# A change to a kernel

A Trainium2 kernel in raw Bass. Each change is traced through the code before it is run; then its result is given, and at the end why.

## The inputs

From the reference program:

~~~python
kernel_name = 'mk_seq_preln_d1_jaxref_r2_746ca2'
~~~

The reference program's inputs, by name, type and shape:

~~~text
L0_attn_x: float32 [8, 1024, 512]
L0_attn_w_qkv: float32 [512, 1536]
L0_attn_wo: float32 [512, 512]
L0_attn_lambda_q1: float32 [32]
L0_attn_lambda_q2: float32 [32]
L0_attn_lambda_k1: float32 [32]
L0_attn_lambda_k2: float32 [32]
L0_attn_norm_w: float32 [16, 32]
L0_ffn_fast_b: float32 [16, 16]
L0_ffn_w_fc: float32 [2048, 512]
L0_ffn_w_proj: float32 [512, 2048]
L0_ffn_u: float32 [2048, 16]
L0_ffn_v: float32 [16, 512]
L0_ffn_gate: float32 []
~~~

## The kernel

This version passes the check below. Parts that the changes do not touch are left out, as marked.

~~~python
import numpy as np
import concourse.bass as bass
from concourse import mybir
from contextlib import ExitStack
F32 = mybir.dt.float32
FR = mybir.dt.float32r
BF16 = mybir.dt.bfloat16
I32 = mybir.dt.int32
ALU = mybir.AluOpType
ACT = mybir.ActivationFunctionType
AX = mybir.AxisListType
B, S, E, H, HD = 8, 1024, 512, 16, 32
HID, RANK = 2048, 16
NP = H // 2
SCALE = float(1.0 / np.sqrt(np.float32(HD)))
LAMBDA_INIT = 0.8
RING = 2
NPB = 4
LAG = 2
SAFE = 32.0
class Queues:
    ENGINES = ("tensor", "scalar", "vector", "gpsimd", "sync")
    def __init__(self, nc, ctx):
        self.nc, self.ctx = nc, ctx
        self.items = {e: [] for e in self.ENGINES}
        self.value = {}
        self.done = {e: self.sem("s_" + e) for e in self.ENGINES[:4]}
    def sem(self, name):
        s = self.ctx.enter_context(self.nc.semaphore(name))
        self.value[name] = 0
        return (name, s)
    def op(self, engine, fn, waits=(), tok=False):
        sem = self.done[engine] if tok else None
        self.items[engine].append((fn, [w for w in waits if w is not None], sem, 1))
        if tok:
            self.value[sem[0]] += 1
            return (sem, self.value[sem[0]])
        return None
    def dma(self, engine, sem, dst, src, waits=(), **how):
        self.items[engine].append((lambda e: e.dma_start(dst, src, **how), [w for w in waits if w is not None], sem, 16))
        self.value[sem[0]] += 16
        return (sem, self.value[sem[0]])
    def expect(self, sem, n):
        self.value[sem[0]] += n
        return (sem, self.value[sem[0]])
    def fence(self, extra=()):
        toks = [self.op(e, lambda eng: eng.drain(), tok=True) for e in self.ENGINES[:4]]
        for e in self.ENGINES:
            self.op(e, None, toks + list(extra))
    def play(self, block):
        at = {"tensor": block.tensor, "scalar": block.scalar, "vector": block.vector, "gpsimd": block.gpsimd,
              "sync": block.sync}
        def body(name):
            def run(eng):
                seen = {}
                for fn, waits, sem, inc in self.items[name]:
                    for (wname, wsem), v in waits:
                        if seen.get(wname, 0) < v:
                            eng.wait_ge(wsem, v)
                            seen[wname] = v
                    if fn is None:
                        continue
                    ins = fn(eng)
                    if sem is not None:
                        ins.then_inc(sem[1], inc)
# ... lines 66 to 68 left out
def build(nc, x, wqkv, wo, lq1, lq2, lk1, lk2, norm_w, fast_b, w_fc, w_proj, u, v, gate, out):
    x2d = nc.dram_tensor("x2_scratch", [B * S, E], F32, kind="Internal").ap()
    qsc = nc.dram_tensor("q_scratch", [2, 4, 8, 3, 16, S], BF16, kind="Internal").ap()
    ksc = nc.dram_tensor("k_scratch", [2, 4, 8, 3, 16, S], BF16, kind="Internal").ap()
    with ExitStack() as top:
        Q = Queues(nc, top)
        op, dma = Q.op, Q.dma
        ps = top.enter_context(nc.psum_tensor("ps", [128, 8, 512], F32))
        def sbuf(ctx, name, shape, dt=F32):
            return ctx.enter_context(nc.sbuf_tensor(name, shape, dt))
# ... lines 79 to 84 left out
        op("scalar", lambda e: (e.preload_act_table_set("natural_log_exp_and_others"), None)[1])
        t_c0 = [op("gpsimd", lambda e: e.memset(ident[:], 0.0), tok=True),
                op("gpsimd", lambda e: e.memset(ind[:], 1.0), tok=True)]
        t_ident = op("gpsimd", lambda e: e.affine_select(out=ident[:], in_=ident[:], compare_op=ALU.not_equal, fill=1.0,
                     base=0, pattern=[[-1, 128]], channel_multiplier=1), [t_c0[0]], tok=True)
        t_i1 = op("gpsimd", lambda e: e.affine_select(out=ind[:], in_=ind[:], compare_op=ALU.is_ge, fill=0.0,
                  base=0, pattern=[[-16, 8]], channel_multiplier=1), [t_c0[1]], tok=True)
        t_ind = op("gpsimd", lambda e: e.affine_select(out=ind[:], in_=ind[:], compare_op=ALU.is_ge, fill=0.0,
                   base=15, pattern=[[16, 8]], channel_multiplier=-1), [t_i1], tok=True)
        t_eps = [op("gpsimd", lambda e: e.memset(eps5, 1e-5), tok=True),
                 op("gpsimd", lambda e: e.memset(eps6, 1e-6), tok=True)]
        s_small = Q.sem("s_small")
        t_gate = dma("sync", s_small, gatec, gate.partition_broadcast(128))
        ln_prev = []
        def layernorm(xin, xout, mv, st6, rs, ln_t, n, waits, put, wout=()):
# ... lines 100 to 103 left out
            def stats(i):
                t.append(op("vector", lambda e: e.bn_stats(st6[:, i, :], xin[:, i, :]), [*waits, *ln_prev], tok=True))
            def gather():
                for i in range(n):
                    a = op("vector", lambda e, i=i: e.bn_aggr(mv[:, i, :], st6[:, i, :]), [t[i]], tok=True)
                t[:] = [a]
            def scale():
                a = t[0]
                l1 = op("scalar", lambda e: e.activation(ln_t[:, 0:n], var, ACT.Ln, bias=eps5), [a] + t_eps, tok=True)
                l2 = op("scalar", lambda e: e.activation(rs[:, 0:n], ln_t[:, 0:n], ACT.Exp, scale=-0.5), [l1], tok=True)
                t[:] = [a, l2]
            def newton():
                a, l2 = t
                c1 = op("vector", lambda e: e.tensor_tensor(h, rs[:, 0:n], rs[:, 0:n], ALU.mult), [l2], tok=True)
                c2 = op("vector", lambda e: e.tensor_scalar(g, var, 1e-5, -0.5, ALU.add, ALU.mult), [a], tok=True)
                c3 = op("vector", lambda e: e.tensor_tensor(h, h, g, ALU.mult), [c1, c2], tok=True)
                c4 = op("vector", lambda e: e.scalar_tensor_tensor(out=rs[:, 8:8 + n], in0=h, scalar=1.5, in1=rs[:, 0:n],
                        op0=ALU.add, op1=ALU.mult), [c3], tok=True)
                t[:] = [c4]
            def apply(i):
                last = op("vector", lambda e: e.tensor_scalar(xout[:, i, :], xin[:, i, :], mv[:, i, 0:1],
                          rs[:, 8 + i:9 + i], ALU.subtract, ALU.mult), [t[0], *wout], tok=True)
                if i == n - 1:
                    ln_prev[:] = [last]
                    put(last)
            return [lambda i=i: stats(i) for i in range(n)] + [gather, scale, newton] + [lambda i=i: apply(i) for i in range(n)]
        with ExitStack() as g1:
# ... lines 131 to 149 left out
            xr = sbuf(g1, "xr", [128, E])
            sqb = sbuf(g1, "sqb", [128, 3, E], BF16)
            indb = sbuf(g1, "indb", [128, 8], BF16)
            blk = sbuf(g1, "blk", [128, 128])
# ... lines 154 to 167 left out
            with ExitStack() as al:
                hml = sbuf(al, "hml", [128, 4, 3, 512], BF16)
                r1 = sbuf(al, "r1", [128, 2, 512])
            with ExitStack() as al:
# ... lines 172 to 176 left out
            def parts(i):
                if i < 4:
                    return [(scf, 4 * i + t, slice(t * 512, t * 512 + 512)) for t in range(4)]
                return [(scp, i - 4, slice(0, 2048))]
            def load_weights(i, waits):
                dst = wf[:, i % 3, :].rearrange("p (t e) -> p t e", t=4) if i < 4 else wf[:, i % 3, :]
                wtok[i] = dma("sync", s_wf[i % 3], dst, wsrc[i], waits)
            def magnitudes(i, waits):
                for sc, col, c in parts(i):
                    abs_tok[i] = op("scalar", lambda e, sc=sc, col=col, c=c: e.activation(
                        ta[:, i % 2, c], wf[:, i % 3, c], ACT.Abs, accum_out=sc[:, 3, col:col + 1]),
                        [wtok[i], *ta_free[i % 2], *waits], tok=True)
            s_w = [Q.sem(f"s_w{k}") for k in range(4)]
            s_wo = Q.sem("s_wo")
            s_x = Q.sem("s_x")
            s_hml = [Q.sem(f"s_hml{i}") for i in range(4)]
            s_ring = [Q.sem(f"s_ring{i}") for i in range(RING)]
            s_mh = Q.sem("s_mh")
# ... lines 195 to 198 left out
            def x_chunk(b, c):
                return x[b, c * 512:(c + 1) * 512, :].rearrange("(t p) e -> p t e", p=128)
            t_x = dma("sync", s_x, xin[:], x_chunk(0, 0))
            wqk = wqkv.rearrange("(k p) n -> p k n", p=128)
            t_w = [dma("sync", s_w[k], wst[:, k, :], wqk[:, k, :]) for k in range(4)]
            for i, l in enumerate((lq1, lk1, lq2, lk2)):
                t_lam = dma("sync", s_small, lam[:, i, :], l.partition_broadcast(128))
            nwr = norm_w.rearrange("(p h) d -> h d p", h=2)
            for i in range(4):
                t_nw = dma("sync", s_small, nw[32 * i:32 * i + 32, :], nwr[i // 2], allow_slow_non_contiguous=True)
            for k in range(4):
                t_wh = op("scalar", lambda e, k=k: e.activation(wqh[:, k, :], wst[:, k, :], ACT.Copy), [t_w[k]], tok=True)
                t_wl = op("vector", lambda e, k=k: e.tensor_tensor(wql[:, k, :], wst[:, k, :], wqh[:, k, :], ALU.subtract),
                          [t_wh], tok=True)
            wos = acc[:, 0, :].rearrange("p (k n) -> p k n", k=4)
            t_w2 = dma("sync", s_wo, wos, wo.rearrange("(k p) n -> p k n", p=128))
            dt_ = small[:, 8:16]
            tl = [op("vector", lambda e, i=i: e.tensor_tensor(lam[:, 2 * i, :], lam[:, 2 * i, :], lam[:, 2 * i + 1, :],
                     ALU.mult), [t_nw], tok=True) for i in range(2)]
            tl = [op("vector", lambda e, i=i: e.tensor_reduce(dt_[:, i:i + 1], lam[:, 2 * i, :], AX.X, ALU.add),
                     [tl[i]], tok=True) for i in range(2)]
            t_le = op("scalar", lambda e: e.activation(dt_[:, 2:4], dt_[:, 0:2], ACT.Exp), tl, tok=True)
            t_ld = op("vector", lambda e: e.tensor_tensor(dt_[:, 4:5], dt_[:, 3:4], dt_[:, 2:3], ALU.subtract), [t_le], tok=True)
            t_lam = op("vector", lambda e: e.tensor_scalar(neglam, dt_[:, 4:5], -LAMBDA_INIT, None, ALU.add), [t_ld], tok=True)
            t_nw = op("vector", lambda e: e.tensor_scalar(nw[:], nw[:], 1.0 - LAMBDA_INIT, None, ALU.mult), [t_nw], tok=True)
            t_indb = op("vector", lambda e: e.tensor_copy(indb[:], ind[:]), [t_ind], tok=True)
            tc = [op("vector", lambda e: e.memset(blk[:], 0.0), tok=True),
                  op("vector", lambda e: e.memset(ones[:], 1.0), tok=True),
                  op("vector", lambda e: e.memset(mx[:], 0.0), tok=True),
                  op("vector", lambda e: e.memset(kst[96:128, :, :, :], 1.0), tok=True)]
            for i in range(4):
                t_blk = op("vector", lambda e, i=i: e.memset(blk[32 * i:32 * i + 32, 32 * i:32 * i + 32], 1.0), [tc[0]], tok=True)
            t_ones = tc[3]
            bank = {i: [] for i in range(8)}
            p_free = [[t_wl, t_wh] for _ in range(NPB)]
            d1_free = [t_wl, t_wh]
            acc_free = [[], []]
            ring_free = [[] for _ in range(RING)]
            hml_free = [[] for _ in range(4)]
            vt_free = []
            mh_free = []
            r_free = [[], []]
            xr_free = []
            sq_free = []
            ot_free = []
            ot_w = []
            r1_free = [[], []]
            ott_free = []
            sqb_free = [[], [], []]
            xin_free = []
            xt_free = []
            xt_tok = {}
            events = {}
            slot = [0]
            dense = [True]
            def at(delay, fn):
                events.setdefault(slot[0] + delay, []).append(fn)
            def tick():
                if dense[0]:
                    filler()
                for fn in events.pop(slot[0], []):
                    fn()
                slot[0] += 1
            fill = []
            urgent = []
            pairs_in, turned, normed = [0], [0], [0]
            busy = {6: False, 7: False}
            queue = {6: [], 7: []}
            def with_bank(bk, fn):
                if busy[bk]:
                    queue[bk].append(fn)
                else:
                    busy[bk] = True
                    fn(bk)
            def read(bk, toks):
                bank[bk] = toks
                busy[bk] = False
                if queue.get(bk):
                    busy[bk] = True
                    at(1, lambda fn=queue[bk].pop(0): fn(bk))
            def filler():
                if urgent:
                    urgent.pop(0)()
                elif fill:
                    fill.pop(0)()
            reg = {}
            def turn(k, bk, t_ln, early):
                for st in range(4):
                    t = op("tensor", lambda e, st=st: e.transpose(
                        ps[:, bk, st * 128:(st + 1) * 128], xin[:, st, k * 128:(k + 1) * 128], ident[:]),
                        [t_ln, t_ident, *bank[bk]], tok=(st == 3))
                def out():
                    a = op("scalar", lambda e: e.activation(xth[:, k, :], ps[:, bk, :], ACT.Copy), [t, *xt_free], tok=True)
                    d = op("vector", lambda e: e.tensor_tensor(xtl[:, k, :], ps[:, bk, :], xth[:, k, :], ALU.subtract),
                           [a, *xt_free], tok=True)
                    xt_tok[k] = d
                    xin_free[:] = [t]
                    read(bk, [a, d])
                if early:
                    at(1, out)
                else:
                    out()
            def project(dst, mcol, lhs, waits):
                n = 0
                for k in range(4):
                    for w, xx in ((wqh, xth), (wql, xth), (wqh, xtl)):
                        if lhs == "w":
                            f = lambda e, k=k, w=w, xx=xx, n=n: e.matmul(
                                dst, w[:, k, mcol:mcol + 128], xx[:, k, :], start=(n == 0), stop=(n == 11))
                        else:
                            f = lambda e, k=k, w=w, xx=xx, n=n: e.matmul(
                                dst, xx[:, k, lhs * 128:(lhs + 1) * 128], w[:, k, mcol:mcol + 512],
                                start=(n == 0), stop=(n == 11))
                        t = op("tensor", f, [*waits, xt_tok[k]], tok=(n == 11))
                        n += 1
                return t
            mcount = [0]
            vcount = [0]
            def qk_tile(b, c, m):
                i = mcount[0]
                mcount[0] += 1
                bk = i % 4
                t = project(ps[:, bk, :], m * 128, "w", [t_wl, *bank[bk]])
                hb, rb_, qb = i % 4, i % 2, i % 3
                p = ps[:, bk, :]
                h_, m_, l_ = (hml[:, hb, j, :] for j in range(3))
                a = op("scalar", lambda e: e.activation(h_, p, ACT.Copy), [t, *hml_free[hb], *d1_free], tok=True)
                d1 = op("vector", lambda e: e.tensor_tensor(r1[:, rb_, :], p, h_, ALU.subtract), [a, *d1_free, *r1_free[rb_]], tok=True)
                d2 = op("vector", lambda e: e.tensor_copy(m_, r1[:, rb_, :]), [d1], tok=True)
                d3 = op("vector", lambda e: e.tensor_tensor(l_, r1[:, rb_, :], m_, ALU.subtract), [d2], tok=True)
                bank[bk] = [a, d1]
                r1_free[rb_] = [d3]
                g = op("gpsimd", lambda e: e.tensor_tensor(sqb[:, qb, :], h_, h_, ALU.mult), [a, *sqb_free[qb]], tok=True)
                sc = (qsc if m < 4 else ksc)[b % 2, m % 4]
                order = (0, 1, 2) if m < 4 else (2, 1, 0)
                for cc, part in enumerate(order):
                    td = dma("gpsimd", s_hml[hb], sc[:, cc, :, c * 512:(c + 1) * 512], hml[:, hb, part, :], [a, d3])
                hml_free[hb] = [td, g]
                nb = 4
                def norms():
                    tn = op("tensor", lambda e: e.matmul(ps[0:8, nb, :], indb[:], sqb[:, qb, :], start=True, stop=True),
                            [g, t_indb, *bank[nb]], tok=True)
                    dn = op("vector", lambda e: e.tensor_reduce(nmx[0:8, c * 8 + m:c * 8 + m + 1], ps[0:8, nb, :], AX.X,
                            ALU.max), [tn], tok=True)
                    bank[nb] = [dn]
                    sqb_free[qb] = [tn]
                    return dn
                return norms, td
            def v_tile(c, st):
                i = mcount[0]
                mcount[0] += 1
                bk = i % 4
                t = project(ps[:, bk, :], 2 * E, st, [t_wl, *bank[bk]])
                a = op("scalar", lambda e: e.activation(vt[:, c * 4 + st, :], ps[:, bk, :], ACT.Copy),
                       [t, *vt_free], tok=True)
                bank[bk] = [a]
                return t, a
            def flag(t_n):
                a = op("vector", lambda e: e.tensor_tensor(nmx[:, 16:24], nmx[:, 0:8], nmx[:, 8:16], ALU.max), [t_n], tok=True)
                a = op("vector", lambda e: e.tensor_tensor(nmx[:, 24:28], nmx[:, 16:20], nmx[:, 20:24], ALU.mult), [a], tok=True)
                a = op("vector", lambda e: e.tensor_scalar(nmx[:, 28:32], nmx[:, 24:28], (SAFE / SCALE) ** 2, None,
                       ALU.is_gt), [a], tok=True)
                a = op("vector", lambda e: e.tensor_reduce(nmx[:, 32:33], nmx[:, 28:32], AX.X, ALU.max), [a], tok=True)
                t = op("tensor", lambda e: e.matmul(ps[0:1, 4, 0:1], nmx[0:8, 32:33], ones[0:8, 0:1], start=True, stop=True),
                       [a, t_ones, *bank[4]], tok=True)
                d = op("vector", lambda e: e.tensor_copy(fl[:], ps[0:1, 4, 0:1]), [t], tok=True)
                bank[4] = [d]
                z = op("vector", lambda e: e.memset(mh[:], 0.0), mh_free, tok=True)
                mh_free.clear()
                def load(name):
                    def fn(e):
                        reg[name] = e.value_load(fl[0:1, 0:1], min_val=0, max_val=8)
                    return fn
                op("tensor", load("tensor"), [d])
                op("vector", load("vector"), [d])
                return z
            def load_pair(b, q, t_sc):
                r = (b * NP + q) % RING
                tile, s0 = q // 2, 4 * (q % 2)
                w = [*t_sc, *ring_free[r]]
                row = 0
                for n in (3, 2, 1):
                    for dst, sc, c0 in ((qst, qsc, 0), (kst, ksc, 3 - n)):
                        t = dma("sync", s_ring[r], dst[row:row + 16 * n, r, :, :],
                                sc[b % 2, tile, s0:s0 + 4, c0:c0 + n].rearrange("s c d n -> (c d) s n"), w)
                    row += 16 * n
                return t
            def shift_pair(b, q, t_zero, t_stack, t_act):
                r = (b * NP + q) % RING
                base_pe, base_dve = Q.value["s_gpe"], Q.value["s_gdve"]
                spe, sdve = s_gpe[1], s_gdve[1]
                n_pe, n_dve = 33, 36
                prev_mh = list(mh_free)
                before = [*t_act, t_stack] + [w for bk in range(4) for w in bank[bk]]
                def pe(e):
                    with e.If(reg["tensor"] > 0):
                        for (_, ws), v_ in before:
                            e.wait_ge(ws, v_)
                        for i in range(32):
                            sl, st = i // 8, i % 8
                            if i >= 2:
                                e.wait_ge(sdve, base_dve + i - 1)
                            for c in range(2):
                                l = e.matmul(ps[:, 2 * (i % 2) + c, :], qst[0:96, r, sl, st * 128:(st + 1) * 128],
                                             kst[0:96, r, sl, c * 512:(c + 1) * 512], start=True, stop=True)
                            l.then_inc(spe, 1)
                        e.wait_ge(sdve, base_dve + 32)
                        e.transpose(ps[:, 0, 0:128], mx[:], ident[:]).then_inc(spe, 1)
                        e.wait_ge(sdve, base_dve + n_dve)
                    with e.Else():
                        e.sem_inc(spe, n_pe)
                def dve(e):
                    with e.If(reg["vector"] > 0):
                        for (_, ws), v_ in prev_mh:
                            e.wait_ge(ws, v_)
                        for i in range(32):
                            e.wait_ge(spe, base_pe + i + 1)
                            e.tensor_reduce(mx[:, i:i + 1], ps[:, 2 * (i % 2):2 * (i % 2) + 2, :], AX.XY, ALU.max)\
                                .then_inc(sdve, 1)
                        e.wait_ge(spe, base_pe + 33)
                        e.tensor_scalar(mh[:, 0, :], ps[0:32, 0, 0:128], -1.0, None, ALU.mult).then_inc(sdve, 1)
                        e.wait_ge(sdve, base_dve + 33)
                        e.scalar_tensor_tensor(out=mr[:], in0=ps[0:32, 0, 0:128], scalar=-1.0, in1=mh[:, 0, :],
                                               op0=ALU.mult, op1=ALU.subtract).then_inc(sdve, 1)
                        e.wait_ge(sdve, base_dve + 34)
                        e.tensor_copy(mh[:, 1, :], mr[:]).then_inc(sdve, 1)
                        e.wait_ge(sdve, base_dve + 35)
                        e.tensor_tensor(mh[:, 2, :], mr[:], mh[:, 1, :], ALU.subtract).then_inc(sdve, 1)
                    with e.Else():
                        e.sem_inc(sdve, n_dve)
                op("tensor", pe)
                op("vector", dve)
                Q.expect(s_gpe, n_pe)
                t_m = Q.expect(s_gdve, n_dve)
                for c in range(3):
                    t = dma("sync", s_ring[r], qst[96 + c:97 + c, r, :, :].rearrange("o s (t i) -> o (s t) i", i=128),
                            mh[:, c, :], [t_m, t_zero, *ring_free[r]])
                mh_free[:] = [t]
                return t
            def post_half(b, p, j, t_pv, t_acc):
                st = {}
                def p_l(a0):
                    st["bl"] = a0
                    def piece(n):
                        for c4 in range(4):
                            a = c4 * 512 + n * 256
                            t = op("tensor", lambda e, c4=c4, a=a: e.matmul(
                                ps[32 * c4:32 * c4 + 32, a0, n * 256:n * 256 + 256], ones[:], acc[:, j, a:a + 256],
                                start=(n == 0), stop=True, skip_group_check=True),
                                [t_acc, t_ones] + (bank[a0] if n == 0 else []), tok=(c4 == 3))
                        if n == 1:
                            st["l"] = t
                            acc_free[j] = [t]
                            at(1, p_r)
                    urgent.append(lambda: piece(0))
                    urgent.append(lambda: piece(1))
                def p_r():
                    a0 = st["bl"]
                    a = op("scalar", lambda e: e.activation(rl[:, j, :], ps[:, a0, :], ACT.Ln), [st["l"], *r_free[j]], tok=True)
                    read(a0, [a])
                    a = op("scalar", lambda e: e.activation(rl[:, j, :], rl[:, j, :], ACT.Exp, scale=-1.0), [a], tok=True)
                    st["r"] = a
                    at(1, p_t)
                def p_t():
                    if j == 0:
                        t = op("vector", lambda e: e.tensor_tensor(rl[:, 0, :], ps[:, 4, :], rl[:, 0, :], ALU.mult),
                               [t_pv, st["r"]], tok=True)
                        bank[4] = [t]
                        ot_w[:] = [t]
                        return
                    assert normed[0] == b * NP + p
                    t = op("vector", lambda e: e.scalar_tensor_tensor(out=ot[:], in0=ps[:, 5, :], scalar=neglam,
                           in1=rl[:, 1, :], op0=ALU.mult, op1=ALU.mult), [t_pv, st["r"], t_lam, *ot_free], tok=True)
                    bank[5] = [t]
                    r_free[1] = [t]
                    t = op("vector", lambda e: e.tensor_tensor(ot[:], ot[:], rl[:, 0, :], ALU.add), [t, *ot_w], tok=True)
                    r_free[0] = [t]
                    st["o"] = t
                    at(3, p_sq)
                def p_sq():
                    assert turned[0] == b * NP + p
                    st["s"] = op("scalar", lambda e: e.activation(sq[:], ot[:], ACT.Square), [st["o"], *sq_free], tok=True)
                    at(1, lambda: with_bank(7, p_rms))
                def p_rms(a0):
                    st["bm"] = a0
                    def piece(n):
                        c = slice(n * 256, n * 256 + 256)
                        t = op("tensor", lambda e: e.matmul(ps[:, a0, c], blk[:], sq[:, c], start=(n == 0), stop=True,
                               skip_group_check=True), [st["s"], t_blk] + (bank[a0] if n == 0 else []), tok=True)
                        if n == 1:
                            st["m"] = t
                            at(3, p_rr)
                    urgent.append(lambda: piece(0))
                    urgent.append(lambda: piece(1))
                def p_rr():
                    a0 = st["bm"]
                    a = op("scalar", lambda e: e.activation(sq[:], ps[:, a0, :], ACT.Ln, bias=eps6, scale=1.0 / HD),
                           [st["m"], *t_eps], tok=True)
                    read(a0, [a])
                    a = op("scalar", lambda e: e.activation(sq[:], sq[:], ACT.Exp, scale=-0.5), [a], tok=True)
                    st["rr"] = a
                    at(1, p_on)
                def p_on():
                    t = op("vector", lambda e: e.scalar_tensor_tensor(out=sq[:], in0=ot[:], scalar=nw[:, p:p + 1], in1=sq[:],
                           op0=ALU.mult, op1=ALU.mult), [st["rr"], st["o"], t_nw], tok=True)
                    ot_free[:] = [t, st["s"]]
                    normed[0] += 1
                    st["on"] = t
                    at(1, lambda: with_bank(6, lambda bk: urgent.append(lambda: p_tr(bk))))
                def p_tr(a0):
                    st["bt"] = a0
                    for k in range(4):
                        t = op("tensor", lambda e, k=k: e.transpose(ps[:, a0, k * 128:(k + 1) * 128],
                               sq[:, k * 128:(k + 1) * 128], ident[:]), [st["on"], *bank[a0]], tok=(k == 3))
                    sq_free[:] = [t]
                    turned[0] += 1
                    st["tr"] = t
                    at(1, p_hl)
                def p_hl():
                    a0 = st["bt"]
                    src = ps[:, a0, :].rearrange("p (k n) -> p k n", k=4)
                    a = op("scalar", lambda e: e.activation(oth[:], src, ACT.Copy), [st["tr"], *ott_free], tok=True)
                    d = op("vector", lambda e: e.tensor_tensor(otl[:], src, oth[:], ALU.subtract), [a, *ott_free], tok=True)
                    read(a0, [a, d])
                    st["hl"] = d
                    assert pairs_in[0] == b * NP + p
                    at(2, lambda: with_bank(6, p_wo))
                def p_wo(a0):
                    st["bw"] = a0
                    st["xr"] = dma("sync", s_xr, xr[:], x[b].rearrange("(d g) e -> g d e", g=32)[4 * p:4 * p + 4], xr_free)
                    todo = [(k, o_, w_) for k in range(4) for o_, w_ in ((oth, woh), (oth, wol), (otl, woh))]
                    def piece(m):
                        for n in range(m, m + 3):
                            k, o_, w_ = todo[n]
                            t = op("tensor", lambda e, k=k, o_=o_, w_=w_, n=n: e.matmul(
                                ps[:, a0, :], o_[:, k, :], w_[:, k, :], start=(n == 0), stop=(n == 11)),
                                [st["hl"], t_wol] + (bank[a0] if n == 0 else []), tok=(n == 11))
                        if m + 3 == 12:
                            ott_free[:] = [t]
                            pairs_in[0] += 1
                            st["wo"] = t
                            at(1, p_x2)
                    for m in range(0, 12, 3):
                        fill.append(lambda m=m: piece(m))
                def p_x2():
                    rows = x2d[b * S:(b + 1) * S, :].rearrange("(d g) e -> g d e", g=32)[4 * p:4 * p + 4]
                    a0 = st["bw"]
                    d = op("vector", lambda e: e.tensor_tensor(xr[:], ps[:, a0, :], xr[:], ALU.add),
                           [st["wo"], st["xr"]], tok=True)
                    read(a0, [d])
                    t = dma("sync", s_x2, rows, xr[:], [d])
                    xr_free[:] = [t]
                at(1, lambda: with_bank(7, p_l))
            ln_tok = {}
            def prefetch_x(b, c):
                ln_tok["x"] = dma("sync", s_x, xin[:], x_chunk(b, c), xin_free)
            def prefetch_ln(b, c):
                return layernorm(xin, xin, mv, st6, rs, ln_t, 4, [ln_tok["x"]], lambda t: ln_tok.update(ln=t))
            ln_tok["x"] = t_x
            for step in prefetch_ln(0, 0):
                step()
            for b in range(B):
                t_sc = {}
                pend = []
                t_n = None
                for c in range(2):
                    if c == 1 or b == 0:
                        for k in range(4):
                            turn(k, k, ln_tok["ln"], False)
                    if c == 0:
                        prefetch_x(b, 1)
                        if b == 0:
                            t_woh = op("scalar", lambda e: e.activation(woh[:], wos, ACT.Copy), [t_w2], tok=True)
                            t_wol = op("vector", lambda e: e.tensor_tensor(wol[:], wos, woh[:], ALU.subtract),
                                       [t_woh], tok=True)
                            acc_free[0] = [t_wol]
                    for m in (0, 4, 1, 5, 2, 6, 3, 7):
                        nrm, td = qk_tile(b, c, m)
                        t_sc.setdefault(m % 4, []).append(td)
                        if c == 1 and m == 6:
                            tl_ = {q: load_pair(b, q, t_sc[0]) for q in range(RING)}
                        pend.append(nrm)
                        if len(pend) > 2:
                            pend.pop(0)()
                        tick()
                    if c == 0:
                        steps = prefetch_ln(b, 1)
                    for st in range(4):
                        t_vp, t_va = v_tile(c, st)
                        if pend:
                            t_n = pend.pop(0)()
                        if c == 0:
                            for step in steps[:3]:
                                step()
                            steps = steps[3:]
                        if c == 1 and st == 2:
                            t_zero = flag(t_n)
                        tick()
                    xt_free[:] = [t_vp]
                d1_end = [t_vp] + [w for f in hml_free for w in f]
                for s in range(NPB):
                    p_free[s] = list(d1_end)
                dense[0] = False
                exp_tok = {}
                s_tok = [None, None]
                last_pv = [None]
                t_ring = {0: shift_pair(b, 0, t_zero, tl_[0], [])}
                if b + 1 < B:
                    prefetch_x(b + 1, 0)
                else:
                    for i in range(3):
                        load_weights(i, [t_vp])
                add_tok = [None]
                sum_tok = {}
                def pv(g, half):
                    q, j, t = g // 16, (g // 8) % 2, g % 8
                    sl = g % NPB
                    for c4 in range(4):
                        hh, ch = c4 // 2, c4 % 2
                        col, s0 = (2 * q + hh) * HD, 256 * half
                        tk = op("tensor", lambda e, c4=c4, hh=hh, ch=ch, col=col, t=t, j=j, sl=sl, s0=s0: e.matmul(
                            ps[32 * c4:32 * c4 + 32, 4 + j, s0:s0 + 256], vt[:, t, col:col + HD],
                            pr[:, sl, hh, ch * 512 + s0:ch * 512 + s0 + 256], start=(t == 0 and half == 0), stop=(t == 7),
                            skip_group_check=True),
                            [exp_tok[g], t_va] + (bank[4 + j] if t == 0 and half == 0 else []), tok=(c4 == 3))
                    if half == 0:
                        return
                    last_pv[0] = tk
                    p_free[sl].append(tk)
                    if t == 7:
                        post_half(b, q, j, tk, sum_tok[(q, j)])
                for g in range(16 * NP):
                    q, j, t = g // 16, (g // 8) % 2, g % 8
                    r = (b * NP + q) % RING
                    sl = g % NPB
                    def score(hh, r=r, j=j, t=t):
                        w = [t_ring[q], *(bank[2 * hh] + bank[2 * hh + 1])]
                        for c in range(2):
                            tk = op("tensor", lambda e, c=c: e.matmul(
                                ps[:, 2 * hh + c, :], kst[0:99, r, 2 * hh + j, t * 128:(t + 1) * 128],
                                qst[0:99, r, 2 * hh + j, c * 512:(c + 1) * 512], start=True, stop=True), w, tok=(c == 1))
                        return tk
                    def expo(hh, tk, sl=sl):
                        a = op("scalar", lambda e: e.activation(pr[:, sl, hh, :].rearrange("p (c n) -> p c n", c=2),
                               ps[:, 2 * hh:2 * hh + 2, :], ACT.Exp, scale=SCALE), [tk, *p_free[sl]], tok=True)
                        bank[2 * hh] = [a]
                        bank[2 * hh + 1] = [a]
                        return a
                    t0 = score(0)
                    if g >= LAG:
                        pv(g - LAG, 0)
                    tS = score(1)
                    if g >= LAG:
                        pv(g - LAG, 1)
                    filler()
                    expo(0, t0)
                    exp_tok[g] = expo(1, tS)
                    p_free[sl] = []
                    if t == 1:
                        d = op("vector", lambda e, j=j, s0=(g - 1) % NPB, s1=sl: e.tensor_tensor(
                            acc[:, j, :], pr[:, s0, :, :].rearrange("p a n -> p (a n)"),
                            pr[:, s1, :, :].rearrange("p a n -> p (a n)"), ALU.add), [exp_tok[g], *acc_free[j]], tok=True)
                        p_free[(g - 1) % NPB].append(d)
                        p_free[sl].append(d)
                        add_tok[0] = d
                    elif t > 1:
                        d = op("vector", lambda e, j=j, s1=sl: e.tensor_tensor(
                            acc[:, j, :], acc[:, j, :], pr[:, s1, :, :].rearrange("p a n -> p (a n)"), ALU.add),
                            [exp_tok[g], add_tok[0]], tok=True)
                        p_free[sl].append(d)
                        add_tok[0] = d
                    if t == 7:
                        sum_tok[(q, j)] = add_tok[0]
                    if g % 16 == 15:
                        ring_free[r] = [tS]
                        if q + RING < NP:
                            tl_[q + RING] = load_pair(b, q + RING, t_sc[(q + RING) // 2])
                    if g % 16 == 8 and q + 1 < NP:
                        t_ring[q + 1] = shift_pair(b, q + 1, t_zero, tl_[q + 1], [exp_tok[g]])
                    if b + 1 < B and g == 16:
                        for n, step in enumerate(prefetch_ln(b + 1, 0)):
                            at(2 * n + (2 if n > 4 else 0), step)
                    if b + 1 < B and 3 <= q < 7 and g % 16 == 10:
                        with_bank(6, lambda b6, k=q - 3: fill.append(lambda: turn(k, b6, ln_tok["ln"], True)))
                    tick()
                for i in range(LAG):
                    pv(16 * NP - LAG + i, 0)
                    pv(16 * NP - LAG + i, 1)
                dense[0] = True
                vt_free[:] = [last_pv[0]]
# ... lines 689 to 694 left out
        with ExitStack() as g2:
# ... lines 696 to 736 left out
            tr_n = [0]
            zb = [op("gpsimd", lambda e: e.memset(fba[:], 0.0), tok=True),
                  op("gpsimd", lambda e: e.memset(vrep[:], 0.0), tok=True),
                  op("gpsimd", lambda e: e.memset(on1[:], 1.0), tok=True)]
            t_u = dma("sync", s_u, us[:], u.rearrange("(t p) r -> p t r", p=128))
            x2_free, xn_free, x2tok, lntok = [[], []], [], {}, {}
            def load_rows(n):
                bf = n % 2
                x2tok[n] = dma("sync", s_x2l[bf], x2[:, bf, :, :],
                               x2d[n * 512:(n + 1) * 512, :].rearrange("(t p) e -> p t e", p=128), x2_free[bf])
            def norm_rows(n):
                return layernorm(x2[:, n % 2], xn, mv2, st62, rs2, ln2, 4, [x2tok[n]], lambda t: lntok.update({n: t}), xn_free)
# ... lines 749 to 751 left out
            for t8 in range(8):
                t_fb = dma("sync", s_fb, fba[16 * t8:16 * t8 + 16, :].rearrange("p (q c) -> p q c", q=4)[:, :, 0:16], fb4, zb)
            for q4 in range(4):
                t_fb = dma("sync", s_fb, vrep[32 * q4:32 * q4 + 16, :], v, zb)
            def ternary(i):
                fc, bf = i < 4, i % 2
                sc, c0, n = (scf, 4 * i, 4) if fc else (scp, i - 4, 1)
                cols = slice(c0, c0 + n)
                d = op("vector", lambda e: e.tensor_scalar(
                    sc[:, 0, cols], sc[:, 3, cols], 1.0 / (512 if fc else 2048), 1e-5, ALU.mult, ALU.max), [abs_tok[i]], tok=True)
                d1 = op("vector", lambda e: e.tensor_scalar(sc[:, 1, cols], sc[:, 0, cols], 0.5, None, ALU.mult), [d], tok=True)
                d2 = op("vector", lambda e: e.tensor_scalar(sc[:, 2, cols], sc[:, 0, cols], -0.5, None, ALU.mult), [d], tok=True)
                below = [op("vector", lambda e, col=col, c=c: e.tensor_scalar(
                    ta[:, bf, c], wf[:, i % 3, c], sc[:, 2, col:col + 1], None, ALU.is_lt), [d2, abs_tok[i]], tok=True)
                    for _, col, c in parts(i)]
                for (_, col, c), d3 in zip(parts(i), below):
                    d4 = op("vector", lambda e, col=col, c=c: e.scalar_tensor_tensor(
                        out=tt[:, bf, c], in0=wf[:, i % 3, c], scalar=sc[:, 1, col:col + 1], in1=ta[:, bf, c],
                        op0=ALU.is_gt, op1=ALU.subtract), [d1, d3, *tt_free[bf]], tok=True)
                ta_free[bf] = [d4]
                if i + 3 < 8:
# ... lines 773 to 795 left out
            d = op("vector", lambda e: e.reciprocal(scf[:, 1, :], scf[:, 0, :]), [d_fc], tok=True)
            d = op("vector", lambda e: e.tensor_scalar(scf[:, 2, :], scf[:, 1, :], gatec, None, ALU.mult), [d, t_gate], tok=True)
            for t in range(16):
                t_us = op("vector", lambda e, t=t: e.tensor_scalar(us[:, t, :], us[:, t, :], scf[:, 2, t:t + 1], None,
                          ALU.mult), [d, t_u], tok=True)
            for t8 in range(8):
                t_fbm = op("vector", lambda e, t8=t8: e.tensor_scalar(fbm[:, t8, :], fba[:], ind[:, t8:t8 + 1], None,
                           ALU.mult), [t_fb, t_ind], tok=True)
            for g in range(2):
                tk = op("tensor", lambda e, g=g: e.transpose(ps[:, 1, g * 128:(g + 1) * 128],
# ... lines 806 to 840 left out
            for n in range(4):
                d = op("vector", lambda e, n=n: e.tensor_scalar(dg[:, n, :], ident[:], scp[:, 0, n:n + 1], None, ALU.mult),
                       [d4], tok=True)
            tk = op("tensor", lambda e: e.matmul(ps[:, 0, :], on1[:], dg[:].rearrange("p a n -> p (a n)"), start=True,
# ... lines 845 to 860 left out
            def turn_rows(n, k):
                bf, bk = n % 2, 6 + k % 2
                for st in range(4):
                    tk = op("tensor", lambda e, st=st, k=k, bk=bk: e.transpose(
                        ps[:, bk, st * 128:(st + 1) * 128], xn[:, st, k * 128:(k + 1) * 128], ident[:]),
                        [lntok[n], *bank[bk]], tok=(st == 3))
                a = op("scalar", lambda e: e.activation(yh[:, bf, k, :], ps[:, bk, :], ACT.Copy), [tk, *y_free[bf]], tok=True)
                d = op("vector", lambda e: e.tensor_tensor(yl[:, bf, k, :], ps[:, bk, :], yh[:, bf, k, :], ALU.subtract),
                       [a, *y_free[bf]], tok=True)
                bank[bk] = [a, d]
                xn_free[:] = [tk]
                ytok[n] = d
# ... lines 873 to 888 left out
            def up(n, i):
# ... lines 890 to 903 left out
                bank[bk] = [a]
                d = op("vector", lambda e: e.tensor_tensor(sb2[:, r2, :], rb[:, r2, :], rb[:, r2, :], ALU.mult),
                       [a, *sb_free[r2]], tok=True)
                rb_free[r2] = [d]
# ... lines 908 to 915 left out
            def down(n, i, hid):
                t_h, r3 = hid
                for rt in range(4):
                    for part, h_ in enumerate((hh_, hl_)):
                        tk = op("tensor", lambda e, rt=rt, h_=h_, part=part: e.matmul(
                            ps[:, rt, :], h_[:, r3, rt * 128:(rt + 1) * 128], tP[:, i, :],
                            start=(i == 0 and part == 0), stop=(i == 15 and part == 1)),
                            [t_h] + (bank[rt] if i == 0 else []), tok=(part == 1 and (rt == 3 or i == 15)))
                    if i == 15:
                        finish(n, rt, tk)
                hid_free[r3] = [tk]
            def finish(n, rt, tk):
                bf = n % 2
                o = rt
                d = op("vector", lambda e: e.tensor_tensor(fo[:, o, :], ps[:, rt, :], prow[:], ALU.mult), [tk, *fo_free[o]], tok=True)
                bank[rt] = [d]
                def residual():
                    t = op("vector", lambda e: e.tensor_tensor(fo[:, o, :], fo[:, o, :], x2[:, bf, rt, :], ALU.add),
                           [d], tok=True)
                    rows = n * 512 + rt * 128
                    fo_free[o] = [dma("sync", s_out[o], out_rows[rows:rows + 128, :], fo[:, o, :], [t])]
                    if rt == 3:
                        x2_free[bf] = [t]
                        if n + 2 < NB2:
                            load_rows(n + 2)
# ... lines 941 to 969 left out
            for fn in later:
                fn()
            op("sync", None, [f[0] for f in fo_free])
        with nc.Block() as block:
            Q.play(block)
_INS = ['L0_attn_x', 'L0_attn_w_qkv', 'L0_attn_wo', 'L0_attn_lambda_q1', 'L0_attn_lambda_q2', 'L0_attn_lambda_k1',
        'L0_attn_lambda_k2', 'L0_attn_norm_w', 'L0_ffn_fast_b', 'L0_ffn_w_fc', 'L0_ffn_w_proj', 'L0_ffn_u', 'L0_ffn_v',
        'L0_ffn_gate']
_OUTS = [((B, S, E), 'float32')]
def kernel(**inputs):
# ... lines 980 to 985 left out
    for name in _INS:
        a = _np.ascontiguousarray(inputs[name])
        arrays[f"in_{name}_dram"] = a
        args.append(nc.dram_tensor(f"in_{name}_dram", a.shape, _mybir.dt.from_np(a.dtype), kind="ExternalInput").ap())
    for i, (shape, dtype) in enumerate(_OUTS):
        dt = _mybir.dt.from_np(_np.dtype(dtype))
        args.append(nc.dram_tensor(f"out_{i}_dram", shape, dt, kind="ExternalOutput").ap())
# ... lines 993 to 997 left out
~~~

## The check

Each version is built for the chip and then run in the instruction-level simulator with its race detector on. The run must end, and the outputs must be finite and agree with the reference within bounds. A version can fail by a data race, a semaphore race, a deadlock, NaN or inf, wrong values, a read of memory that it has not written, or a refusal by the build. The simulator fills memory that was never written with NaN and refuses most reads of bytes that still belong to an earlier tile.

## Change 1, to the kernel above

~~~diff
--- before.py
+++ after.py
@@ -326,13 +326,13 @@
                 d1 = op("vector", lambda e: e.tensor_tensor(r1[:, rb_, :], p, h_, ALU.subtract), [a, *d1_free, *r1_free[rb_]], tok=True)
                 d2 = op("vector", lambda e: e.tensor_copy(m_, r1[:, rb_, :]), [d1], tok=True)
                 d3 = op("vector", lambda e: e.tensor_tensor(l_, r1[:, rb_, :], m_, ALU.subtract), [d2], tok=True)
-                bank[bk] = [a, d1]
+                g = op("scalar", lambda e: e.activation(sqb[:, qb, :], p, ACT.Square), [t, *sqb_free[qb]], tok=True)
+                bank[bk] = [g, d1]
                 r1_free[rb_] = [d3]
-                g = op("gpsimd", lambda e: e.tensor_tensor(sqb[:, qb, :], h_, h_, ALU.mult), [a, *sqb_free[qb]], tok=True)
                 sc = (qsc if m < 4 else ksc)[b % 2, m % 4]
                 order = (0, 1, 2) if m < 4 else (2, 1, 0)
                 for cc, part in enumerate(order):
-                    td = dma("gpsimd", s_hml[hb], sc[:, cc, :, c * 512:(c + 1) * 512], hml[:, hb, part, :], [a, d3])
+                    td = dma("sync", s_hml[hb], sc[:, cc, :, c * 512:(c + 1) * 512], hml[:, hb, part, :], [a, d3])
                 hml_free[hb] = [td, g]
                 nb = 4
                 def norms():
@@ -575,7 +575,7 @@
                     for m in (0, 4, 1, 5, 2, 6, 3, 7):
                         nrm, td = qk_tile(b, c, m)
                         t_sc.setdefault(m % 4, []).append(td)
-                        if c == 1 and m == 6:
+                        if c == 1 and m == 5:
                             tl_ = {q: load_pair(b, q, t_sc[0]) for q in range(RING)}
                         pend.append(nrm)
                         if len(pend) > 2:
~~~

### Trace

1. The diff, hunk by hunk.
- Hunk 1a: `g` becomes a ScalarE `Square` of `p` (bank `bk = i % 4`) into `sqb[:, qb, :]`, waiting on `t` and `sqb_free[qb]`. `bank[bk]` becomes `[g, d1]`.
- Hunk 1b: the GpSimd product of `h_` by `h_` is removed, along with its wait on `a`.
- Hunk 1c: the three stores of `hml` to `qsc`/`ksc` move from the gpsimd queue to sync, still on `s_hml[hb]`.
- Hunk 2: the first two `load_pair` calls move from `m == 6` to `m == 5`, with c = 1.

2. Does the earlier load still have its data? The order of m is 0, 4, 1, 5, 2, 6, 3, 7. `t_sc.setdefault(m % 4, [])` puts m = 0 and m = 4 under key 0. At c = 1, m = 5, key 0 holds four tokens: both m for c = 0 and both for c = 1. `load_pair` for q = 0 and 1 uses tile `q // 2` = 0, so no later tile is read. `w = [*t_sc, *ring_free[r]]` carries all four.

3. Are the `s_hml` counts exact? For b = 0, c = 0, m = 0: i = 0, hb = 0, and three DMAs reach 48. m = 2 has i = 4, hb = 0, and reaches 96. Its `a` waits on `hml_free[0]`, which holds the token 48, before writing `h_`. Its stores wait on `a`, so they cannot fill the first wait. Each c advances `mcount` by 12 (8 qk tiles and 4 v tiles), so c = 1, m = 0 has i = 12, hb = 0 again, with the same chain. The Trainium skill's DMA page requires the full count, and each wait is for the full total.

4. Can the sync queue block for ever? `load_pair` now precedes the stores of m = 2, 6, 3 and 7. It waits for the m = 0 and m = 4 stores, earlier on sync, and for `ring_free[r] = [tS]` from the previous batch. Those scores need `shift_pair` loads that were queued earlier. The next stores need `a` and `d3`, neither of which needs the new load. For b = 0 `ring_free` is empty; for b = 7 it holds pairs 6 and 7 of batch 6. No cycle forms.

5. Are the `sqb` slots safe? With i = 3, qb = 0, the norms of tile 0 ran after tile 2 was appended (`if len(pend) > 2`), so `sqb_free[0] = [tn]` is set and waited on. The middle trip i = 6 follows norms 3 in the same way. At i = 12 the v tiles have drained `pend`. The matmul in `norms` waits on the new `g`. The write is bf16 into SBUF and the input is fp32 PSUM, legal for ScalarE. `Square` is already used by `p_sq`, and squaring before rounding only slightly alters a threshold flag.

6. Is `hml` still protected after `g` stops reading it? The stores wait on `a` and `d3`, and `hml_free` keeps `td`, so the overwrite stays ordered. The sync DMAs copy bf16 to bf16, so no cast is involved.

7. Is the next write of the bank ordered? `bank[bk] = [g, d1]` omits `a`, but `g` follows `a` on ScalarE's strict FIFO, and its token has the higher value of the same semaphore. The matmul at i + 4 waits for both readers.

8. Are the two readers ordered against each other? For i = 0: `a` reads bank 0 on ScalarE; `d1` on VectorE reads `p` after waiting on `a`; `g` on ScalarE reads `p` after waiting only on `t` and `sqb_free`. Once `a` ends, `d1` and `g` are both ready. Neither waits on the other. Both cover all 128 partitions and 512 columns of bank 0. Before the change, `g` read `h_` in SBUF, and `a` then `d1` were the only PSUM readers, in a chain.

9. Does a pair of reads matter? The Trainium skill's PSUM page says that ScalarE and VectorE accesses to one bank and quadrant at once raise a collision, reads against reads included, with wrong data possible. The pair recurs on all 16 qk tiles of each batch. At i = 1 ScalarE goes straight from `a` to `g` on bank 1, while `d1` starts from the same `a`. The other two-engine readers, `turn` and `p_hl`, hold `d` behind `a`, with no second ScalarE read.

10. The left-out lines of `layernorm` and `play` do not add a wait visible here. Scratch movement, semaphore counts and slots all close. The remaining fault is the unordered ScalarE and VectorE reads of one PSUM bank, which should be met at the first qk tile as a bank conflict. The doubt is whether the detector counts two reads as a conflict; if it does not, the version should pass.

Verdict before the run: it fails with a data race (chance of passing: 37 in 100).

### Result

The version failed with a data race.

~~~text
PsumBankConflict: PSUM bank conflict (core 0): DVE READ(ps) and the earlier Activation READ(ps) both use PSUM bank 0, partitions 0-31, and nothing orders them: the earlier instruction is Activation instruction #14 and engine DVE is only synchronized with Activation instructions through #13.
Prior Instruction I-32705 : ACT Activation out=[dt.bfloat16@sqb_set:[[1536, 128], [1, 512]]] in=[dt.float32@ps_set:[[4096, 128], [1, 512]], 0, 1, 0] func=ActivationFunctionType.Square  update:S[s_scalar]++1
Current Instruction I-40710 : DVE TensorTensor wait:S[s_scalar]>=13 out=[dt.float32@r1_set:[[1024, 128], [1, 512]]] in=[dt.float32@ps_set:[[4096, 128], [1, 512]], dt.bfloat16@hml_set:[[6144, 128], [1, 512]]] op=AluOpType.subtract  update:S[s_vector]++1
~~~

## Trying a fix

Step 8 found this. Activation #14, I-32705, is the `Square` `g`; I-40710 is `d1`, whose `s_scalar` wait for 13 covers `a` only. A repair that keeps `g` on `p` must order `g` and `d1`; a wait of `g` on `d1` leaves the residue chain as it was.

~~~diff
--- before.py
+++ after.py
@@ -327,5 +327,5 @@
                 d2 = op("vector", lambda e: e.tensor_copy(m_, r1[:, rb_, :]), [d1], tok=True)
                 d3 = op("vector", lambda e: e.tensor_tensor(l_, r1[:, rb_, :], m_, ALU.subtract), [d2], tok=True)
-                g = op("scalar", lambda e: e.activation(sqb[:, qb, :], p, ACT.Square), [t, *sqb_free[qb]], tok=True)
+                g = op("scalar", lambda e: e.activation(sqb[:, qb, :], p, ACT.Square), [t, d1, *sqb_free[qb]], tok=True)
                 bank[bk] = [g, d1]
                 r1_free[rb_] = [d3]
~~~

The bank is now read by `a`, then `d1`, then `g`, and the next matmul there still waits for both `g` and `d1`. The new wait names an earlier token, and `d1` needs nothing that ScalarE issues after `g`, so no cycle arises. No count or space changes. The remaining risk is a second fault from the stores on sync or the earlier loads, whose recounted waits hold. Chance of passing: 88 in 100.

The patched version passed the check.

The run confirms that ordering `g` after `d1` clears the conflict, and that no second fault shows with the stores on sync and the loads at `m == 5`; it was not run on a chip. The patch cures the fault. It gives up the overlap of `g` with `d1`, and ScalarE work queued behind `g` then waits for `d1` too; `t` in the wait is redundant. `turn`, `p_hl` and `turn_rows` need no mending. The two moves of DMAs were not tested alone.

## Why change 1 failed

The checker reports two engines' accesses to one PSUM bank, here in partitions 0-31, that nothing orders, reads included. The Trainium skill's PSUM page says that on the chip two engines must not access one bank in the same 32-partition quadrant at once, reads included. Here both reads become ready when `a` ends, so on a chip they could collide and return wrong data; this was not run. Before the change the gpsimd product read `h_` in SBUF, so the bank had only two readers, already chained.

The trace in hindsight. The forecast was right. Steps 8 and 9 decided it. One phrase in step 9 is false: "The other two-engine readers, `turn` and `p_hl`" leaves out `turn_rows`, whose `a` and `d` both read `ps[:, bk, :]`; there too `d` waits on `a`, so nothing follows from the omission. The recounted numbers hold: 48 and 96 on `s_hml[0]`, i = 12 with hb = 0, and 16 qk tiles per batch. The result settles step 10's doubt: the detector counts two reads as a conflict. Step 5's statement that squaring before rounding "only slightly alters" the flag was not measured; the patched version keeps that square of `p`, and its outputs passed the check.

To carry over. When an operation's input moves from an SBUF copy back to the PSUM bank it came from, list every access to that bank in the same 32-partition quadrant and check that each cross-engine pair is ordered, directly or through a chain of waits, reads included. A wait on an engine's earlier instruction does not cover its next one.
